# A change to a kernel

A Trainium2 kernel in raw Bass. Each change is traced through the code before it is run; then its result is given, and at the end why.

## The inputs

From the reference program:

~~~python
kernel_name = 'mk_decoder_preln_d1_seqx_r4_d61a82'
~~~

The reference program's inputs, by name, type and shape:

~~~text
x: float32 [8, 100, 256]
ctx_768: float32 [8, 361, 192]
L0_attn_a_logit: float32 [256]
L0_attn_W_dx: float32 [272, 256]
L0_attn_b_dx: float32 [256]
L0_attn_W_x: float32 [272, 256]
L0_attn_b_x: float32 [256]
L0_attn_W_gx: float32 [256, 256]
L0_attn_b_gx: float32 [256]
L0_attn_W_ga: float32 [256, 256]
L0_attn_b_ga: float32 [256]
L0_attn_W_o: float32 [256, 256]
L0_attn_b_o: float32 [256]
L0_xattn_Wq: float32 [256, 256]
L0_xattn_bq: float32 [256]
L0_xattn_Wk: float32 [192, 256]
L0_xattn_bk: float32 [256]
L0_xattn_Wv: float32 [192, 256]
L0_xattn_bv: float32 [256]
L0_xattn_Wo: float32 [256, 256]
L0_xattn_bo: float32 [256]
L0_ffn_Wg: float32 [256, 8]
L0_ffn_bg: float32 [8]
L0_ffn_W1: float32 [8, 256, 1024]
L0_ffn_b1: float32 [8, 1024]
L0_ffn_W2: float32 [8, 1024, 256]
L0_ffn_b2: float32 [8, 256]
~~~

## The kernel

This version passes the check below. Parts that the changes do not touch are left out, as marked.

~~~python
from contextlib import ExitStack
import concourse.bass as bass
import numpy as np
# ... lines 4 to 9 stand in the diff
AX = mybir.AxisListType
B, S, D = 8, 100, 256
C, DC = 361, 192
E, F, TOPK = 8, 1024, 2
PE_DIM = 16
CAP = -(-12 * B * S * TOPK // (10 * E))
HD = 32
EPS = 1e-5
P = 128
KD, KF = D // P, F // P
T = B * S
NG, GB = 2, B // 2
GT = GB * S
NC = 3
CR = -(-C // NC)
CP = NC * CR
CE = C + 1
DA = DC + 1
DB = DA - P
HR = CAP // 2
# ... lines 30 to 35 stand in the diff
C_LM = C_ID + P
# ... lines 37 to 44 stand in the diff
V_ALL = V_B1 + E * KF
R_PE, R_WX, R_WDX, R_BO = 0, S, S + D, S + 2 * D
R_ALL = S + 3 * D
L_X, L_DX, L_GX, L_GA, L_O = range(5)
A_WQ, A_WK, A_WV, A_WO = 0, D, D + DA, D + DA + DC
A_ALL = A_WO + D
def layer_kernel(nc, x, consts, vectors, rows, w_lru, w_att, y_turned, y_rows, wg, bg, w1, w2, b2,
                 xn_dram, out):
    with ExitStack() as ctx, ExitStack() as front:
        def sb(name, shape, dt=F32, where=ctx):
            return where.enter_context(nc.sbuf_tensor(name, shape, dt))
        def sem(name):
            return ctx.enter_context(nc.semaphore(name))
        bank = [ctx.enter_context(nc.psum_tensor(f"bank{i}", [P, 512], F32)) for i in range(8)]
        cst = sb("cst", [P, C_ALL])
        vec = sb("vec", [P, V_ALL])
        x_sb = sb("x_sb", [S, B, D])
        xn_sb = sb("xn_sb", [S, B, D])
        xnT = sb("xnT", [P, KD, T])
        stats = sb("stats", [S, B, 6])
        mv = sb("mv", [S, B, 2])
        veps = sb("veps", [S, B])
        rstd = sb("rstd", [S, B])
        pw = sb("pw", [P, B])
        b2_sb = sb("b2_sb", [HR, E, D])
        bg_sb = sb("bg_sb", [S, E])
# ... lines 71 to 83 left out
        wg_sb = fb("wg_sb", [P, KD, E])
        yT = fb("yT", [P, 2, B * CE])
        yr = fb("yr", [CR, B * NC, DC])
        nlog = fb("nlog", [P, 2])
        ae = fb("ae", [P, 2])
# ... lines 89 to 103 left out
        probs = fb("probs", [S, 2, CP])
# ... lines 105 to 110 left out
        split_slot(1)
        lg = sb("lg", [S, B, E])
        top = sb("top", [S, B, 8])
        topi = sb("topi", [S, B, 8], U32)
# ... lines 115 to 134 stand in the diff
        get_idx = sb("get_idx", [HR, NH], U32)
        xe = sb("xe", [HR, 2, 2, D])
        xeT_hi = [sb(f"xeT_hi{i}", [P, KD, CAP], F32R) for i in range(2)]
        xeT_lo = [sb(f"xeT_lo{i}", [P, KD, CAP], F32R) for i in range(2)]
        hid = sb("hid", [P, KF, CAP])
        hid_hi = [sb(f"hid_hi{i}", [P, KF, CAP], F32R) for i in range(2)]
        hid_lo = [sb(f"hid_lo{i}", [P, KF, CAP], F32R) for i in range(2)]
        y_sb = sb("y_sb", [HR, 2, 2, D])
        ident = cst[:, C_ID:C_ID + P]
        ones = cst[:, C_ONE:C_ONE + P]
        ld_x = [sem(f"ld_x{g}") for g in range(NG)]
        ld_small, ld_rows, ld_lru, ld_att, ld_yT, ld_yr, ld_moe = (
            sem(n) for n in ("ld_small", "ld_rows", "ld_lru", "ld_att", "ld_yT", "ld_yr", "ld_moe"))
        ld_raw = [sem(f"ld_raw{i}") for i in range(RAW)]
        st_xn, st_out = sem("st_xn"), sem("st_out")
        v_chain, a_chain, p_chain = sem("v_chain"), sem("a_chain"), sem("p_chain")
        var_ready, rstd_ready, xn_ready = sem("var_ready"), sem("rstd_ready"), sem("xn_ready")
        nlog_ready, elog_ready, ae_ready, sin_ready = (
            sem(n) for n in ("nlog_ready", "elog_ready", "ae_ready", "sin_ready"))
        pe_tabs, tabs_ready, xt_ready = sem("pe_tabs"), sem("tabs_ready"), sem("xt_ready")
        bvb_ready = sem("bvb_ready")
        pe_turn, turn0_ready, turn1_ready = sem("pe_turn"), sem("turn0_ready"), sem("turn1_ready")
        pe_xh, xh_ready = sem("pe_xh"), sem("xh_ready")
        pe_setup, setup_ready = sem("pe_setup"), sem("setup_ready")
        pe_gate, gate_ready, sq_ready, rt_ready = (
            sem(n) for n in ("pe_gate", "gate_ready", "sq_ready", "rt_ready"))
        gxh_ready, h_ready = sem("gxh_ready"), sem("h_ready")
        pe_x2, x2_ready, xb_ready = sem("pe_x2"), sem("x2_ready"), sem("xb_ready")
        pe_q, q0_ready, q1_ready = sem("pe_q"), sem("q0_ready"), sem("q1_ready")
        pad_ready = sem("pad_ready")
# ... lines 165 to 171 stand in the diff
        w_hi, w_lo = sem("w_hi"), sem("w_lo")
        got = [sem(f"got{i}") for i in range(2)]
        put = sem("put")
        pe_xeT, xe_hi, xe_lo = sem("pe_xeT"), sem("xe_hi"), sem("xe_lo")
        pe_hid, hid_ready, hid_hi_ready, hid_lo_ready = (
            sem(n) for n in ("pe_hid", "hid_ready", "hid_hi_ready", "hid_lo_ready"))
        pe_y, y_ready = sem("pe_y"), sem("y_ready")
        block = ctx.enter_context(nc.Block())
        def tok(g):
            return slice(g * GT, (g + 1) * GT)
        def row_tok(b):
            return slice(b * S, (b + 1) * S)
# ... lines 184 to 189 left out
        def split_of(u):
            hi, lo = ((w1_hi, w1_lo), (w2_hi, w2_lo))[u % 2]
            s = (u // 2) % 2
            flat = "p a b -> p (a b)"
            return hi[s][:, :, :].rearrange(flat), lo[s][:, :, :].rearrange(flat)
        @block.sync
        def _(sp):
            sp.dma_start(x_sb[:, 0:GB, :], x[:, 0:GB, :]).then_inc(ld_x[0], 16)
            sp.dma_start(cst[:, :], consts).then_inc(ld_small, 16)
# ... lines 199 to 203 left out
            sp.dma_start(wg_sb[:, :, :], wg).then_inc(ld_moe, 16)
            sp.dma_start(bg_sb[:, :], bg.to_broadcast([S, E])).then_inc(ld_moe, 16)
            sp.dma_start(b2_sb[:, :, :], b2.unsqueeze(0).to_broadcast([HR, E, D])).then_inc(ld_moe, 16)
            for u in range(RAW):
                raw_load(sp, u)
            sp.wait_ge(ld_moe, 48)
# ... lines 210 to 213 left out
            for g in range(NG):
                bs = slice(g * GB, (g + 1) * GB)
                sp.wait_ge(x3_ready, (g + 1) * GB)
                sp.dma_start(out[tok(g), :].rearrange("(b t) d -> t b d", t=S),
                             x_sb[:, bs, :]).then_inc(st_out, 16)
                sp.wait_ge(xn_ready, 2 * B + (g + 1) * GB)
                sp.dma_start(xn_dram[tok(g), :].rearrange("(b t) d -> t b d", t=S),
                             xn_sb[:, bs, :]).then_inc(st_xn, 16)
            for u in range(RAW + 2, 2 * E):
# ... lines 223 to 225 left out
        @block.gpsimd
        def _(pool):
            links = [0]
            def link(ins):
# ... lines 230 to 252 stand in the diff
                pool.wait_ge(xn_ready, (g + 1) * GB)
                pool.tensor_tensor(x_sb[:, bs, :], x_sb[:, bs, :],
                                   dxtab[:, :].unsqueeze(1).to_broadcast([S, GB, D]),
                                   ALU.add).then_inc(xt_ready, 1)
            for g in range(NG):
                for m in range(2):
                    pool.wait_ge(gate_ready, 4 * g + 2 * m + 2)
# ... lines 260 to 276 stand in the diff
                for j in range(2):
                    h = 2 * e + j
                    pool.indirect_dma_start(
                        xe[:, e % 2, j, :], None, xn_dram,
                        bass.IndirectOffsetOnAxis(ap=get_idx[:, h:h + 1], axis=0),
                        bounds_check=T - 1, oob_is_err=False).then_inc(got[e % 2], 16)
            def scatter_add(e):
                pool.wait_ge(put, 32 * e) if e else pool.wait_ge(st_out, 48)
                for j in range(2):
                    h = 2 * e + j
                    pool.wait_ge(y_ready, h + 1)
                    pool.indirect_dma_start(
# ... lines 289 to 291 left out
                        compute_op=ALU.add).then_inc(put, 16)
# ... lines 293 to 297 left out
            for e in range(E):
                if e + 3 < E:
                    gather(e + 3)
                scatter_add(e)
            pool.wait_ge(put, 32 * E)
        @block.scalar
        def _(act):
            links = [0]
            def link(ins):
                links[0] += 1
                ins.then_inc(a_chain, 1)
                act.wait_ge(a_chain, links[0])
# ... lines 310 to 315 stand in the diff
                    act.wait_ge(pe_hid if u % 2 == 0 else pe_y,
                                (4 if u % 2 == 0 else 2) * (u // 2 - 1))
                act.activation(split_of(u)[0], raw[u % RAW][:, :], ACT.Copy).then_inc(w_hi, 1)
            act.dma_start(rows_sb[:, :], rows).then_inc(ld_rows, 16)
# ... lines 320 to 322 left out
            act.activation(nlog[:, :], nlog[:, :], ACT.Exp).then_inc(elog_ready, 1)
            turn_evac(0, bank[1])
            turn_evac(1, bank[1])
# ... lines 326 to 330 left out
            act.activation(qbs[0:DB, 1:2], bank[6][0:DB, 401:402], ACT.Copy, scale=SCALE).then_inc(setup_ready, 1)
            act.wait_ge(pe_setup, 2)
            act.activation(wvo[:, 0, :], bank[7][:, 0:D], ACT.Copy).then_inc(setup_ready, 1)
            act.activation(wvo[0:DC - P, 1, :], bank[7][0:DC - P, D:2 * D], ACT.Copy).then_inc(setup_ready, 1)
            act.wait_ge(pe_setup, 3)
            act.activation(brow[:, :], bank[0][0:S, 0:D], ACT.Copy).then_inc(setup_ready, 2)
            for g in range(NG):
                for m in range(2):
# ... lines 339 to 346 left out
                    act.activation(rt[:, m, tok(g)], ga[:, m, tok(g)], ACT.Square,
                                   scale=ae[:, m:m + 1]).then_inc(sq_ready, 1)
            for n in range(4):
                act.wait_ge(sq_ready, n + 1)
                act.activation(rt[:, n % 2, tok(n // 2)], rt[:, n % 2, tok(n // 2)], ACT.Sqrt,
                               bias=1.0, scale=-1.0).then_inc(rt_ready, 1)
            w_high(0)
            w_high(1)
            for g in range(NG):
                turn_evac(2 + g, bank[1])
                act.wait_ge(pe_q, 2 * g + 2)
                act.activation(qT[0:DB, 1, tok(g)], bank[3][0:DB, 0:GT], ACT.Identity,
                               bias=qbs[0:DB, 1:2], scale=SCALE).then_inc(q1_ready, 1)
            act.wait_ge(pad_ready, 1)
            for b in range(B):
                act.wait_ge(nmax_ready, b + 1)
                if b >= 2:
                    act.wait_ge(pe_pT, b - 1)
                act.activation(probs[:, b % 2, 0:C], bank[4 + b % 2][0:S, 0:C], ACT.Exp,
                               bias=nmax[:, b:b + 1], accum_out=psums[:, b:b + 1]).then_inc(probs_ready, 1)
# ... lines 367 to 369 left out
                act.activation(pT[:, b % 2, :], bank[6][0:CR, 0:NC * S], ACT.Copy).then_inc(pT_ready, 1)
                act.wait_ge(pe_z, b + 1)
                if b >= 2:
                    act.wait_ge(pe_x3, b - 1)
# ... lines 374 to 385 stand in the diff
                    act.wait_ge(pe_hid, 4 * (e - 1))
                act.activation(xeT_hi[e % 2][:, :, :], bank[6 + e % 2][:, 0:KD * CAP],
                               ACT.Copy).then_inc(xe_hi, 1)
            def hidden(e):
                for f in range(KF):
# ... lines 391 to 393 left out
                    act.activation(hid[:, f, :], bank[f // 2][:, (f % 2) * CAP:(f % 2 + 1) * CAP],
                                   ACT.Gelu_apprx_tanh,
                                   bias=vec[:, V_B1 + e * KF + f:V_B1 + e * KF + f + 1]).then_inc(hid_ready, 1)
                    if f % 4 == 3:
# ... lines 398 to 400 left out
                        act.activation(hid_hi[e % 2][:, f - 3:f + 1, :], hid[:, f - 3:f + 1, :],
                                       ACT.Copy).then_inc(hid_hi_ready, 1)
            xe_high(0)
            xe_high(1)
            hidden(0)
# ... lines 406 to 416 stand in the diff
                g = n % 2
                for b in range(GB):
                    pe.wait_ge(xn_ready, B * (n // 2) + g * GB + b + 1)
                    for k in range(KD):
                        mm = pe.transpose(banks[k][:, row_tok(b)], xn_sb[:, g * GB + b, k * P:(k + 1) * P],
                                          ident[0:S, 0:S])
                        if b == GB - 1:
                            mm.then_inc(pe_turn, 1)
            def lru_mm(dst, w, m, rhs_of):
                for k in range(KD):
                    mm = pe.matmul(dst, wl[:, w, k, m * P:(m + 1) * P], rhs_of(k), start=k == 0, stop=k == KD - 1)
# ... lines 428 to 437 left out
            def xh_products(g):
                pe.wait_ge(turn0_ready, g + 1)
                pe.wait_ge(turn1_ready, g + 1)
                for m in range(2):
                    lru_mm(bank[2 + 2 * g + m][:, 0:GT], L_X, m, lambda k: xnT[:, k, tok(g)]).then_inc(pe_xh, 1)
# ... lines 443 to 450 left out
            for m, n in ((0, P), (1, DB)):
                for k in range(KD):
                    mm = pe.matmul(bank[6][0:n, 400 + m:401 + m], wa[:, k, A_WK + m * P:A_WK + m * P + n],
                                   vec[:, V_BQ + k:V_BQ + k + 1], start=k == 0, stop=k == KD - 1)
            mm.then_inc(pe_setup, 1)
            pe.wait_ge(tabs_ready, 3)
            for m, n in ((0, P), (1, DC - P)):
                for k in range(KD):
                    mm = pe.matmul(bank[7][0:n, m * D:(m + 1) * D], wa[:, k, A_WV + m * P:A_WV + m * P + n],
                                   wa[:, k, A_WO:A_WO + D], start=k == 0, stop=k == KD - 1)
            mm.then_inc(pe_setup, 1)
            pe.wait_ge(bvb_ready, 1)
            for k in range(KD):
# ... lines 464 to 470 stand in the diff
                    if j == 0:
                        pe.wait_ge(setup_ready, 5)
# ... lines 473 to 485 stand in the diff
                        mm = pe.matmul(bank[4 + pair][0:S, i * D:(i + 1) * D], xh[:, k, row_tok(2 * pair + i)],
# ... lines 487 to 492 stand in the diff
                if g == 1:
                    pe.wait_ge(q0_ready, 1)
                    pe.wait_ge(q1_ready, 1)
                for m, n in ((0, P), (1, DB)):
                    for k in range(KD):
                        mm = pe.matmul(bank[2 + m][0:n, 0:GT], m_sb[:, k, m * P:m * P + n], xnT[:, k, tok(g)],
                                       start=k == 0, stop=k == KD - 1)
                    mm.then_inc(pe_q, 1)
            def scores(b):
# ... lines 502 to 505 left out
                pe.wait_ge(q0_ready, b // GB + 1)
                pe.wait_ge(q1_ready, b // GB + 1)
                for m, n in ((0, P), (1, DB)):
                    mm = pe.matmul(bank[4 + b % 2][0:S, 0:CE], qT[0:n, m, row_tok(b)],
                                   yT[0:n, m, b * CE:(b + 1) * CE], start=m == 0, stop=m == 1)
                mm.then_inc(pe_score, 1)
            def turn_probs(b):
# ... lines 513 to 515 left out
                for c in range(NC):
                    mm = pe.transpose(bank[6][0:CR, c * S:(c + 1) * S], probs[:, b % 2, c * CR:(c + 1) * CR],
                                      ident[0:S, 0:S])
                mm.then_inc(pe_pT, 1)
            def mix(b):
# ... lines 521 to 523 left out
                for m, n in ((0, P), (1, DC - P)):
                    for c in range(NC):
                        mm = pe.matmul(bank[7][0:n, m * S:(m + 1) * S], yr[:, b * NC + c, m * P:m * P + n],
                                       pT[:, b % 2, c * S:(c + 1) * S], start=c == 0, stop=c == NC - 1)
                mm.then_inc(pe_z, 1)
            def project(b):
                pe.wait_ge(z_ready, b + 1)
                if b >= 2:
                    pe.wait_ge(x3_ready, b - 1)
                for m, n in ((0, P), (1, DC - P)):
# ... lines 534 to 579 stand in the diff
                pe.matmul(dst, a[0], b[1], start=False, stop=False)
                return pe.matmul(dst, a[1], b[0], start=False, stop=last)
            def turn_rows(e):
# ... lines 583 to 585 left out
                for k in range(KD):
                    for j in range(2):
                        mm = pe.transpose(bank[6 + e % 2][:, k * CAP + j * HR:k * CAP + (j + 1) * HR],
                                          xe[:, e % 2, j, k * P:(k + 1) * P], ident[0:HR, 0:HR])
                mm.then_inc(pe_xeT, 1)
            def up(e):
# ... lines 592 to 594 left out
                for f in range(KF):
                    if e >= 1 and f % 2 == 0:
                        pe.wait_ge(hid_ready, KF * (e - 1) + f + 2)
                    for k in range(KD):
                        fs = slice(f * P, (f + 1) * P)
                        mm = split_mm(bank[f // 2][:, (f % 2) * CAP:(f % 2 + 1) * CAP],
                                      (w1_hi[s][:, k, fs], w1_lo[s][:, k, fs]),
                                      (xeT_hi[s][:, k, :], xeT_lo[s][:, k, :]), k == 0, k == KD - 1)
                    if f % 2 == 1:
                        mm.then_inc(pe_hid, 1)
            def down(e):
                pe.wait_ge(w_lo, 2 * e + 2)
                s = e % 2
                for j in range(2):
# ... lines 609 to 611 left out
                    for f in range(KF):
                        if j == 0 and f % 4 == 0:
                            pe.wait_ge(hid_lo_ready, 2 * e + f // 4 + 1)
                        mm = split_mm(bank[4 + j][0:HR, 0:D], (hid_hi[s][:, f, hs], hid_lo[s][:, f, hs]),
                                      (w2_hi[s][:, f, :], w2_lo[s][:, f, :]), f == 0, f == KF - 1)
                    mm.then_inc(pe_y, 1)
# ... lines 618 to 620 left out
            for e in range(E):
                if e + 2 < E:
                    turn_rows(e + 2)
                if e + 1 < E:
# ... lines 625 to 627 left out
        def _(dve):
            links = [0]
            def link(ins):
# ... lines 631 to 647 stand in the diff
            def w_low(u, parts=1, part=0):
                n = KF * D // parts
                cols = slice(part * n, (part + 1) * n)
                dve.wait_ge(w_hi, u + 1)
                hi, lo = split_of(u)
# ... lines 653 to 666 stand in the diff
            dve.wait_ge(pe_tabs, 1)
            dve.tensor_scalar(dxtab[:, :], bank[7][0:S, D:2 * D], 0.5, None, ALU.mult).then_inc(tabs_ready, 1)
            for k in range(KD):
                ins = dve.tensor_copy(bvb[:, k, :], vec[:, V_BV + k:V_BV + k + 1].to_broadcast([P, S]))
            ins.then_inc(bvb_ready, 1)
            dve.wait_ge(sin_ready, 1)
            for m in range(2):
                dve.tensor_scalar(xtab[:, m, :], bank[7][:, m * S:(m + 1) * S], s_in[:, m:m + 1], None,
                                  ALU.mult).then_inc(tabs_ready, 1)
            dve.wait_ge(tabs_ready, 3)
            for g in range(NG):
                if g == 1:
                    turn_evac(1, bank[0])
                for m in range(2):
                    dve.wait_ge(pe_xh, 2 * g + m + 1)
                    dve.scalar_tensor_tensor(
# ... lines 683 to 685 left out
                        ALU.mult, ALU.add).then_inc(xh_ready, 1)
            for g in range(NG):
                for m in range(2):
# ... lines 689 to 691 left out
                    link(dve.tensor_scalar(a, a, ae[:, m:m + 1], None, ALU.mult))
                    dve.memset(a[:, 0:GT:S], 0.0)
                    dve.wait_ge(gxh_ready, n + 1)
                    dve.wait_ge(rt_ready, n + 1)
                    link(dve.tensor_tensor(gx[:, m, tok(g)], gx[:, m, tok(g)], rt[:, m, tok(g)], ALU.mult))
# ... lines 697 to 715 stand in the diff
                                  ALU.add, ALU.mult).then_inc(q0_ready, 1)
            def row_max(b):
                dve.wait_ge(pe_score, b + 1)
                dve.tensor_reduce(nmax[:, b:b + 1], bank[4 + b % 2][0:S, 0:C], AX.X, ALU.max,
                                  negate=True).then_inc(nmax_ready, 1)
            def x3_evac(b):
                dve.wait_ge(pe_x3, b + 1)
                dve.wait_ge(xb_ready, b // GB + 1)
                link(dve.reciprocal(rsum[:, b:b + 1], psums[:, b:b + 1]))
# ... lines 725 to 757 stand in the diff
                                 topi[:, :, 0:TOPK].rearrange("p b k -> p k b")))
            dve.tensor_tensor(hot[:, :, :], chosen[:, :].unsqueeze(1).to_broadcast([S, E, KB]),
                              cst[0:S, C_EXP:C_EXP + E * KB].rearrange("p (e k) -> p e k", e=E),
# ... lines 761 to 795 stand in the diff
                    "p (k r) -> p k r", k=KD), xeT_hi[e % 2][:, :, :].bitcast(F32), ALU.subtract).then_inc(xe_lo, 1)
            def hidden_low(e):
                for n in range(2):
                    fs = slice(4 * n, 4 * n + 4)
                    dve.wait_ge(hid_hi_ready, 2 * e + n + 1)
                    dve.tensor_tensor(hid_lo[e % 2][:, fs, :], hid[:, fs, :], hid_hi[e % 2][:, fs, :].bitcast(F32),
                                      ALU.subtract).then_inc(hid_lo_ready, 1)
            def y_rows_out(e):
                for j in range(2):
# ... lines 805 to 809 left out
                    link(dve.tensor_tensor(yo, bank[4 + j][0:HR, 0:D], b2_sb[:, e, :], ALU.add))
                    dve.tensor_scalar(yo, yo, slot_gate[:, h:h + 1], None, ALU.mult).then_inc(y_ready, 1)
            w_low(2)
# ... lines 813 to 827 stand in the diff
    div = np.exp(np.arange(0, PE_DIM, 2, dtype=np.float32) * np.float32(-np.log(10000.0) / PE_DIM))
    pe = np.zeros((S, PE_DIM), np.float32)
    pe[:, 0::2] = np.sin(at * div)
    pe[:, 1::2] = np.cos(at * div)
    return (pe / np.float32(10) / np.float32(10)).T
def constants():
    c = np.zeros((P, C_ALL), np.float32)
    row = np.arange(P)
    c[:, C_ID:C_ID + P] = np.eye(P)
    c[:, C_LM:C_LM + S] = (row[:, None] < np.arange(S)[None]) - 1.0
# ... lines 838 to 844 stand in the diff
def kernel(**inputs):
    import numpy as _np
    import concourse.bacc as _bacc
# ... lines 848 to 852 left out
    def cols(w):
        return w.reshape(-1, P).T
# ... lines 855 to 897 left out
~~~

## The check

Each version is built for the chip and then run in the instruction-level simulator with its race detector on. The run must end, and the outputs must be finite and agree with the reference within bounds. A version can fail by a data race, a semaphore race, a deadlock, NaN or inf, wrong values, a read of memory that it has not written, or a refusal by the build. The simulator fills memory that was never written with NaN and refuses most reads of bytes that still belong to an earlier tile. The race detector takes semaphore waits and drains, with what follows from them, as order. Queue order serves between TensorE's matmuls and transposes, except in the row-tile case below; on another engine it does not order a compute instruction's write after an earlier compute instruction's read, whatever the distance. It also counts as data races, when nothing orders them, two engines on one PSUM bank and 32-partition quadrant, reads included; two matmuls from different row tiles of one tiling mode into one bank and quadrant; and two Pool instructions in which different Q7 cores both read or both write the same 16 partitions, the cores being counted from each operand's start partition. A wait on an engine's compute instruction covers its earlier compute instructions. Most reads of SBUF or PSUM bytes last written under another tensor's name are refused, padding included.

## Change 1, to the kernel above

~~~diff
--- before.py
+++ after.py
@@ -4,6 +4,7 @@
 from concourse import mybir
 F32 = mybir.dt.float32
 F32R = mybir.dt.float32r
+BF16 = mybir.dt.bfloat16
 U32 = mybir.dt.uint32
 ALU = mybir.AluOpType
 ACT = mybir.ActivationFunctionType
@@ -30,6 +31,7 @@
 NH = 2 * E
 KB = TOPK * B
 OUT_ROWS = T + CAP
+NQ = 5
 RAW = 4
 SCALE = 1.0 / float(np.sqrt(HD))
 C_ID = 0
@@ -37,8 +39,9 @@
 C_ONE = C_LM + S
 C_MASK = C_ONE + P
 C_EXP = C_MASK + P
-C_TOK = C_EXP + P
-C_ROW = C_TOK + KB
+C_TOKH = C_EXP + P
+C_TOKL = C_TOKH + KB
+C_ROW = C_TOKL + KB
 C_SPARE = C_ROW + HR
 C_ALL = C_SPARE + NH
 V_LOGIT, V_BGX, V_BGA, V_BQ, V_BV, V_B1 = 0, 2, 4, 6, 8, 10
@@ -115,20 +118,23 @@
         dlog = sb("dlog", [S, B])
         e2 = sb("e2", [S, B])
         den = sb("den", [S, B])
-        gate = sb("gate", [S, TOPK, B])
+        gate = sb("gate", [S, KB])
         chosen = sb("chosen", [S, KB])
-        hot = sb("hot", [S, E, KB])
+        hot = sb("hot", [S, E, KB], BF16)
         cum = sb("cum", [S, E * KB])
         pos = sb("pos", [S, E * KB])
-        kept = sb("kept", [S, E, KB])
+        kept = sb("kept", [S, E, KB], BF16)
         posk = sb("posk", [S, E, KB])
         own = sb("own", [S, KB])
-        low = sb("low", [S, KB])
-        ishi = sb("ishi", [S, KB])
-        hoth = sb("hoth", [S, KB, E, 2])
-        tokv = sb("tokv", [S, KB])
-        rhs = sb("rhs", [S, KB, 2, NH])
-        hotl = sb("hotl", [S, KB, HR])
+        low = sb("low", [S, KB], BF16)
+        ishi = sb("ishi", [S, KB], BF16)
+        hoth = sb("hoth", [S, E, 2, KB], BF16)
+        tokq = sb("tokq", [S, NQ, KB], BF16)
+        rhs = sb("rhs", [S, NQ, NH, KB], BF16)
+        hotl = sb("hotl", [S, HR, KB], BF16)
+        rows_b = sb("rows_b", [S, HR, KB], BF16)
+        lm_b = sb("lm_b", [S, S], BF16)
+        one_b = sb("one_b", [S, S], BF16)
         slot_gate = sb("slot_gate", [HR, NH])
         slot_tok = sb("slot_tok", [HR, NH])
         put_idx = sb("put_idx", [HR, NH], U32)
@@ -165,7 +171,9 @@
         pe_score, nmax_ready, probs_ready = sem("pe_score"), sem("nmax_ready"), sem("probs_ready")
         pe_pT, pT_ready, pe_z, z_ready = sem("pe_pT"), sem("pT_ready"), sem("pe_z"), sem("z_ready")
         pe_x3, x3_ready = sem("pe_x3"), sem("x3_ready")
-        pe_logits, dlog_ready, e2_ready = sem("pe_logits"), sem("dlog_ready"), sem("e2_ready")
+        pe_turn3, turn3_ready, pe_logits, lg_ready = (
+            sem(n) for n in ("pe_turn3", "turn3_ready", "pe_logits", "lg_ready"))
+        dlog_ready, e2_ready = sem("dlog_ready"), sem("e2_ready")
         hot_ready, pe_count, map_ready, pe_map = (
             sem(n) for n in ("hot_ready", "pe_count", "map_ready", "pe_map"))
         idx_ready = sem("idx_ready")
@@ -230,23 +238,24 @@
                 links[0] += 1
                 ins.then_inc(p_chain, 1)
                 pool.wait_ge(p_chain, links[0])
-            def rstd_pair(n):
-                pr = slice(2 * (n % 4), 2 * (n % 4) + 2)
-                pool.wait_ge(var_ready, n + 1)
-                link(pool.tensor_scalar(veps[:, pr], mv[:, pr, 1], EPS, None, ALU.add))
-                pool.tensor_tensor(rstd[:, pr], veps[:, pr], pw[0:S, 0:2], ALU.pow).then_inc(rstd_ready, 1)
-            pool.memset(probs[:, :, C:CP], 0.0).then_inc(pad_ready, 1)
+            def rstd_of(layer, b):
+                pool.wait_ge(var_ready, B * layer + b + 1)
+                link(pool.tensor_scalar(veps[:, b:b + 1], mv[:, b, 1:2], EPS, None, ALU.add))
+                pool.tensor_tensor(rstd[:, b:b + 1], veps[:, b:b + 1], pw[0:S, 0:1], ALU.pow).then_inc(rstd_ready, 1)
+            link(pool.memset(pw[:, :], -0.5))
             link(pool.memset(half[:, :], 0.5))
-            link(pool.memset(pw[:, :], -0.5))
-            for n in range(4):
-                rstd_pair(n)
             pool.wait_ge(ld_small, 32)
             pool.tensor_scalar(nlog[:, :], vec[:, V_LOGIT:V_LOGIT + 2], -1.0, 80.0,
                                ALU.mult, ALU.min).then_inc(nlog_ready, 1)
+            for b in range(GB):
+                rstd_of(0, b)
             pool.wait_ge(ae_ready, 1)
             link(pool.tensor_tensor(s_in[:, :], ae[:, :], ae[:, :], ALU.mult))
             link(pool.tensor_scalar(s_in[:, :], s_in[:, :], -1.0, 1.0, ALU.mult, ALU.add))
             pool.tensor_tensor(s_in[:, :], s_in[:, :], half[:, :], ALU.pow).then_inc(sin_ready, 1)
+            for b in range(GB, B):
+                rstd_of(0, b)
+            pool.memset(probs[:, :, C:CP], 0.0).then_inc(pad_ready, 1)
             pool.wait_ge(tabs_ready, 3)
             for g in range(NG):
                 bs = slice(g * GB, (g + 1) * GB)
@@ -260,17 +269,17 @@
                     pool.wait_ge(xh_ready, 2 * g + m + 1)
                     pool.tensor_tensor(gx[:, m, tok(g)], gx[:, m, tok(g)], xh[:, m, tok(g)],
                                        ALU.mult).then_inc(gxh_ready, 1)
+            for b in range(B):
+                rstd_of(1, b)
             for g in range(NG):
-                for n in range(2):
-                    rstd_pair(4 + 2 * g + n)
                 bs = slice(g * GB, (g + 1) * GB)
                 pool.wait_ge(xn_ready, B + (g + 1) * GB)
                 pool.wait_ge(setup_ready, 5)
                 pool.tensor_tensor(x_sb[:, bs, :], x_sb[:, bs, :],
                                    brow[:, :].unsqueeze(1).to_broadcast([S, GB, D]),
                                    ALU.add).then_inc(xb_ready, 1)
-            for n in range(4):
-                rstd_pair(8 + n)
+            for b in range(B):
+                rstd_of(2, b)
             def gather(e):
                 if e >= 2:
                     pool.wait_ge(pe_xeT, e - 1)
@@ -310,6 +319,11 @@
             def turn_evac(n, src):
                 act.wait_ge(pe_turn, 2 * n + 2)
                 act.activation(xnT[:, 1, tok(n % 2)], src[:, 0:GT], ACT.Copy).then_inc(turn1_ready, 1)
+            def turn_pair_evac(p):
+                act.wait_ge(pe_turn3, p + 1)
+                act.activation(xnT[:, :, 2 * p * S:2 * (p + 1) * S],
+                               bank[2 + p % 2][:, 0:2 * KD * S].rearrange("p (k t) -> p k t", k=KD),
+                               ACT.Copy).then_inc(turn3_ready, 1)
             def w_high(u):
                 act.wait_ge(ld_raw[u % RAW], 16 * (u // RAW + 1))
                 if u >= 4:
@@ -374,12 +388,14 @@
                 act.activation(zT[:, b % 2, 0, :], bank[7][:, 0:S], ACT.Copy)
                 act.activation(zT[0:DC - P, b % 2, 1, :], bank[7][0:DC - P, S:2 * S],
                                ACT.Copy).then_inc(z_ready, 1)
-            for g in range(NG):
-                turn_evac(4 + g, bank[3])
+                if b >= 4 and b % 2 == 0:
+                    turn_pair_evac(b // 2 - 2)
+            turn_pair_evac(2)
+            turn_pair_evac(3)
             act.wait_ge(dlog_ready, 1)
             act.activation(e2[:, :], dlog[:, :], ACT.Exp).then_inc(e2_ready, 1)
+            act.wait_ge(pe_logits, 4)
             w_high(2)
-            w_high(3)
             def xe_high(e):
                 act.wait_ge(pe_xeT, e + 1)
                 if e >= 2:
@@ -406,11 +422,12 @@
             for e in range(E):
                 if e + 2 < E:
                     xe_high(e + 2)
+                if e + 1 < E:
+                    w_high(2 * (e + 1) + 1)
+                if e + 2 < E:
                     w_high(2 * (e + 2))
                 if e + 1 < E:
                     hidden(e + 1)
-                if e + 2 < E:
-                    w_high(2 * (e + 2) + 1)
         @block.tensor
         def _(pe):
             def turn(n, banks):
@@ -464,7 +481,7 @@
                 pe.matmul(bank[0][0:S, 0:D], bvb[:, k, :], wa[:, k, A_WO:A_WO + D], start=k == 0, stop=False)
             pe.matmul(bank[0][0:S, 0:D], ones[0:1, 0:S], rows_sb[0:1, R_BO:R_BO + D],
                       start=False, stop=True).then_inc(pe_setup, 1)
-            for g in range(NG):
+            def gate_products(g):
                 pe.wait_ge(xh_ready, 2 * g + 2)
                 for i, (w, m) in enumerate(((L_GA, 0), (L_GX, 0), (L_GA, 1), (L_GX, 1))):
                     j = 4 * g + i
@@ -473,13 +490,13 @@
                     if j >= 4:
                         pe.wait_ge(gate_ready, j - 3)
                     lru_mm(bank[i][:, 0:GT], w, m, lambda k: xh[:, k, tok(g)]).then_inc(pe_gate, 1)
-            for pair in range(4):
+            def dx_products(pair):
                 for i in range(2):
                     for k in range(KD):
                         pe.matmul(bank[4 + pair][0:S, i * D:(i + 1) * D], xnT[:, k, row_tok(2 * pair + i)],
                                   wl[:, L_DX, k, :], start=(i == 0 and k == 0), stop=False,
                                   skip_group_check=True)
-            for pair in range(4):
+            def h_products(pair):
                 pe.wait_ge(h_ready, 2 * (pair // 2) + 2)
                 for i in range(2):
                     for k in range(KD):
@@ -487,6 +504,13 @@
                                        wl[:, L_O, k, :], start=False, stop=(i == 1 and k == KD - 1),
                                        skip_group_check=True)
                 mm.then_inc(pe_x2, 1)
+            gate_products(0)
+            gate_products(1)
+            for g in range(NG):
+                dx_products(2 * g)
+                dx_products(2 * g + 1)
+                h_products(2 * g)
+                h_products(2 * g + 1)
             def q_products(g):
                 pe.wait_ge(turn0_ready, 3 + g)
                 pe.wait_ge(turn1_ready, 3 + g)
@@ -534,46 +558,62 @@
                     mm = pe.matmul(bank[b % 2][0:S, 0:D], zT[0:n, b % 2, m, :], wvo[0:n, m, :],
                                    start=m == 0, stop=m == 1)
                 mm.then_inc(pe_x3, 1)
+            def turn3(p):
+                if p < 2:
+                    pe.wait_ge(q0_ready, 2)
+                    pe.wait_ge(q1_ready, 2)
+                else:
+                    pe.wait_ge(lg_ready, p - 1)
+                for i in range(2):
+                    pe.wait_ge(xn_ready, 2 * B + 2 * p + i + 1)
+                    for k in range(KD):
+                        c = (k * 2 + i) * S
+                        mm = pe.transpose(bank[2 + p % 2][:, c:c + S], xn_sb[:, 2 * p + i, k * P:(k + 1) * P],
+                                          ident[0:S, 0:S])
+                mm.then_inc(pe_turn3, 1)
+            def logits(p):
+                pe.wait_ge(ld_moe, 48)
+                pe.wait_ge(turn3_ready, p + 1)
+                for i in range(2):
+                    for k in range(KD):
+                        c = 2 * KD * S + i * E
+                        mm = pe.matmul(bank[2 + p % 2][0:S, c:c + E], xnT[:, k, row_tok(2 * p + i)], wg_sb[:, k, :],
+                                       start=k == 0, stop=k == KD - 1)
+                mm.then_inc(pe_logits, 1)
             pe.wait_ge(gate_ready, 8)
             turn(2, bank[0:2])
             q_products(0)
             pe.wait_ge(ld_yT, 16)
             scores(0)
             scores(1)
-            turn(3, bank[0:2])
-            q_products(1)
             pe.wait_ge(ld_yr, 16)
             for b in range(B):
                 turn_probs(b)
                 if b + 2 < B:
                     scores(b + 2)
                 mix(b)
+                if b == 0:
+                    turn(3, bank[0:2])
+                    q_products(1)
                 if b >= 1:
                     project(b - 1)
-                if b == 6:
-                    pe.wait_ge(q0_ready, 2)
-                    pe.wait_ge(q1_ready, 2)
-                    turn(4, bank[2:4])
+                if b >= 4 and b % 2 == 0:
+                    turn3(b // 2 - 2)
+                if b >= 5 and b % 2 == 1:
+                    logits((b - 5) // 2)
             project(B - 1)
-            pe.wait_ge(turn0_ready, 5)
-            pe.wait_ge(turn1_ready, 5)
-            turn(5, bank[2:4])
-            pe.wait_ge(ld_moe, 48)
-            pe.wait_ge(turn0_ready, 6)
-            pe.wait_ge(turn1_ready, 6)
-            for b in range(B):
-                for k in range(KD):
-                    mm = pe.matmul(bank[4][0:S, b * E:(b + 1) * E], xnT[:, k, row_tok(b)], wg_sb[:, k, :],
-                                   start=k == 0, stop=k == KD - 1)
-            mm.then_inc(pe_logits, 1)
+            turn3(2)
+            logits(2)
+            turn3(3)
+            logits(3)
             pe.wait_ge(hot_ready, 1)
             hots = hot[:, :, :].rearrange("p e k -> p (e k)")
-            pe.matmul(bank[5][0:S, 0:P], cst[0:S, C_LM:C_LM + S], hots, start=True, stop=True)
-            pe.matmul(bank[5][0:S, P:2 * P], ones[0:S, 0:S], hots, start=True, stop=True).then_inc(pe_count, 1)
+            pe.matmul(bank[5][0:S, 0:P], lm_b[:, :], hots, start=True, stop=True)
+            pe.matmul(bank[5][0:S, P:2 * P], one_b[:, :], hots, start=True, stop=True).then_inc(pe_count, 1)
             pe.wait_ge(map_ready, 1)
             for n in range(KB):
-                mm = pe.matmul(bank[4][0:HR, 0:2 * NH], hotl[:, n, :],
-                               rhs[:, n, :, :].rearrange("p q h -> p (q h)"), start=n == 0, stop=n == KB - 1)
+                mm = pe.matmul(bank[4][0:HR, 0:NQ * NH], hotl[:, :, n],
+                               rhs[:, :, :, n].rearrange("p q h -> p (q h)"), start=n == 0, stop=n == KB - 1)
             mm.then_inc(pe_map, 1)
             def split_mm(dst, a, b, first, last):
                 pe.matmul(dst, a[0], b[0], start=first, stop=False)
@@ -631,17 +671,13 @@
                 links[0] += 1
                 ins.then_inc(v_chain, 1)
                 dve.wait_ge(v_chain, links[0])
-            def ln_stats(layer, pair):
-                for b in (2 * pair, 2 * pair + 1):
-                    link(dve.bn_stats(stats[:, b, :], x_sb[:, b, :]))
-                    ins = dve.bn_aggr(mv[:, b, :], stats[:, b, :])
-                ins.then_inc(var_ready, 1)
-                dve.wait_ge(var_ready, 4 * layer + pair + 1)
-            def ln_scale(layer, pair):
-                dve.wait_ge(rstd_ready, 4 * layer + pair + 1)
-                for b in (2 * pair, 2 * pair + 1):
-                    dve.tensor_scalar(xn_sb[:, b, :], x_sb[:, b, :], mv[:, b, 0:1], rstd[:, b:b + 1],
-                                      ALU.subtract, ALU.mult).then_inc(xn_ready, 1)
+            def ln_stats(layer, b):
+                link(dve.bn_stats(stats[:, b, :], x_sb[:, b, :]))
+                dve.bn_aggr(mv[:, b, :], stats[:, b, :]).then_inc(var_ready, 1)
+            def ln_scale(layer, b):
+                dve.wait_ge(rstd_ready, B * layer + b + 1)
+                dve.tensor_scalar(xn_sb[:, b, :], x_sb[:, b, :], mv[:, b, 0:1], rstd[:, b:b + 1],
+                                  ALU.subtract, ALU.mult).then_inc(xn_ready, 1)
             def turn_evac(n, src):
                 dve.wait_ge(pe_turn, 2 * n + 1)
                 dve.tensor_copy(xnT[:, 0, tok(n % 2)], src[:, 0:GT]).then_inc(turn0_ready, 1)
@@ -653,14 +689,15 @@
                 ins = dve.tensor_tensor(lo[:, cols], raw[u % RAW][:, cols], hi[:, cols].bitcast(F32), ALU.subtract)
                 if part == parts - 1:
                     ins.then_inc(w_lo, 1)
-            for pair in range(4):
-                if pair % 2 == 0:
-                    dve.wait_ge(ld_x[pair // 2], 16)
-                ln_stats(0, pair)
-                if pair >= 1:
-                    ln_scale(0, pair - 1)
-            ln_scale(0, 3)
-            turn_evac(0, bank[0])
+            for b in range(B + 1):
+                if b % GB == 0 and b < B:
+                    dve.wait_ge(ld_x[b // GB], 16)
+                if b < B:
+                    ln_stats(0, b)
+                if b >= 1:
+                    ln_scale(0, b - 1)
+                if b == GB + 1:
+                    turn_evac(0, bank[0])
             dve.wait_ge(elog_ready, 1)
             link(dve.tensor_scalar(nlog[:, :], nlog[:, :], 1.0, None, ALU.add))
             dve.reciprocal(ae[:, :], nlog[:, :]).then_inc(ae_ready, 1)
@@ -697,19 +734,14 @@
                     dve.wait_ge(pe_gate, 4 * g + 4)
                     dve.tensor_tensor_scan(xh[:, m, tok(g)], a, gx[:, m, tok(g)], 0.0,
                                            ALU.mult, ALU.add).then_inc(h_ready, 1)
-            for pair in range(4):
+            def x2_evac(pair):
                 dve.wait_ge(pe_x2, pair + 1)
                 dve.wait_ge(xt_ready, pair // 2 + 1)
                 xp = x_sb[:, 2 * pair:2 * pair + 2, :].rearrange("p b d -> p (b d)")
                 dve.scalar_tensor_tensor(xp, bank[4 + pair][0:S, :], 0.5, xp,
                                          ALU.mult, ALU.add).then_inc(x2_ready, 1)
                 dve.wait_ge(x2_ready, pair + 1)
-                ln_stats(1, pair)
-                if pair >= 1:
-                    ln_scale(1, pair - 1)
-            ln_scale(1, 3)
-            for g in range(NG):
-                turn_evac(2 + g, bank[0])
+            def q_evac(g):
                 dve.wait_ge(pe_q, 2 * g + 1)
                 dve.wait_ge(setup_ready, 1)
                 dve.tensor_scalar(qT[:, 0, tok(g)], bank[2][:, 0:GT], qb[:, 0:1], SCALE,
@@ -725,33 +757,65 @@
                 dve.scalar_tensor_tensor(x_sb[:, b, :], bank[b % 2][0:S, 0:D], rsum[:, b:b + 1], x_sb[:, b, :],
                                          ALU.mult, ALU.add).then_inc(x3_ready, 1)
                 dve.wait_ge(x3_ready, b + 1)
-                if b % 2 == 1:
-                    ln_stats(2, b // 2)
+                ln_stats(2, b)
+            def best(p):
+                pr = slice(2 * p, 2 * p + 2)
+                dve.wait_ge(pe_logits, p + 1)
+                c = 2 * KD * S
+                dve.tensor_tensor(lg[:, pr, :], bank[2 + p % 2][0:S, c:c + 2 * E].rearrange("p (b e) -> p b e", e=E),
+                                  bg_sb[:, :].unsqueeze(1).to_broadcast([S, 2, E]), ALU.add).then_inc(lg_ready, 1)
+                dve.wait_ge(lg_ready, p + 1)
+                dve.max(top[:, 2 * p, :], lg[:, 2 * p, :])
+                link(dve.max(top[:, 2 * p + 1, :], lg[:, 2 * p + 1, :]))
+                for b in (2 * p, 2 * p + 1):
+                    dve.max_index(topi[:, b, :], top[:, b, :], lg[:, b, :])
+            x2_evac(0)
+            ln_stats(1, 0)
+            ln_stats(1, 1)
+            x2_evac(1)
+            ln_scale(1, 0)
+            ln_stats(1, 2)
+            ln_scale(1, 1)
+            ln_stats(1, 3)
+            ln_scale(1, 2)
+            ln_scale(1, 3)
+            x2_evac(2)
+            turn_evac(2, bank[0])
+            ln_stats(1, 4)
+            ln_stats(1, 5)
+            x2_evac(3)
+            q_evac(0)
+            ln_scale(1, 4)
+            ln_stats(1, 6)
+            ln_scale(1, 5)
+            ln_stats(1, 7)
             row_max(0)
+            ln_scale(1, 6)
+            ln_scale(1, 7)
             row_max(1)
             for b in range(B):
-                w_low(b // 4, 4, b % 4)
+                if b == 1:
+                    turn_evac(3, bank[0])
+                    q_evac(1)
                 if b + 2 < B:
                     row_max(b + 2)
+                w_low(b // 4, 4, b % 4)
+                if b >= 2:
+                    ln_scale(2, b - 2)
                 if b >= 1:
                     x3_evac(b - 1)
-                    if b % 2 == 0:
-                        pass
-                    elif b >= 3:
-                        ln_scale(2, (b - 3) // 2)
-                if b == 7:
-                    turn_evac(4, bank[2])
+                if b >= 6 and b % 2 == 0:
+                    best(b // 2 - 3)
+            ln_scale(2, B - 2)
             x3_evac(B - 1)
-            ln_scale(2, 3)
-            turn_evac(5, bank[2])
-            dve.wait_ge(pe_logits, 1)
-            link(dve.tensor_tensor(lg[:, :, :], bank[4][0:S, 0:B * E].rearrange("p (b e) -> p b e", e=E),
-                                   bg_sb[:, :].unsqueeze(1).to_broadcast([S, B, E]), ALU.add))
-            for b in range(B):
-                ins = dve.max(top[:, b, :], lg[:, b, :])
-            link(ins)
-            for b in range(B):
-                dve.max_index(topi[:, b, :], top[:, b, :], lg[:, b, :])
+            best(1)
+            ln_scale(2, B - 1)
+            best(2)
+            dve.tensor_copy(lm_b[:, :], cst[0:S, C_LM:C_LM + S])
+            dve.tensor_copy(one_b[:, :], cst[0:S, C_ONE:C_ONE + S])
+            dve.tensor_copy(tokq[:, 0, :], cst[0:S, C_TOKH:C_TOKH + KB])
+            dve.tensor_copy(rows_b[:, :, :], cst[0:S, C_ROW:C_ROW + HR].unsqueeze(2).to_broadcast([S, HR, KB]))
+            best(3)
             dve.tensor_tensor(dlog[:, :], top[:, :, 1], top[:, :, 0], ALU.subtract).then_inc(dlog_ready, 1)
             dve.wait_ge(dlog_ready, 1)
             link(dve.tensor_copy(chosen[:, :].rearrange("p (k b) -> p k b", k=TOPK),
@@ -761,35 +825,42 @@
                               ALU.is_equal).then_inc(hot_ready, 1)
             dve.wait_ge(e2_ready, 1)
             link(dve.tensor_scalar(den[:, :], e2[:, :], 1.0, None, ALU.add))
-            link(dve.reciprocal(gate[:, 0, :], den[:, :]))
-            link(dve.tensor_tensor(gate[:, 1, :], gate[:, 0, :], e2[:, :], ALU.mult))
+            link(dve.reciprocal(gate[:, 0:B], den[:, :]))
+            link(dve.tensor_tensor(gate[:, B:2 * B], gate[:, 0:B], e2[:, :], ALU.mult))
+            for n in range(3):
+                link(dve.tensor_copy(tokq[:, 2 + n, :], gate[:, :]))
+                if n < 2:
+                    link(dve.tensor_tensor(gate[:, :], gate[:, :], tokq[:, 2 + n, :], ALU.subtract))
             dve.wait_ge(pe_count, 1)
             link(dve.tensor_tensor_scan(cum[:, :], cst[0:S, C_MASK:C_MASK + E * KB], bank[5][0:S, P:2 * P], 0.0,
                                         ALU.mult, ALU.add))
             link(dve.tensor_tensor(pos[:, :], bank[5][0:S, 0:P], cum[:, :], ALU.add))
             flat = "p e k -> p (e k)"
-            link(dve.scalar_tensor_tensor(kept[:, :, :].rearrange(flat), pos[:, :], float(CAP),
-                                          hot[:, :, :].rearrange(flat), ALU.is_lt, ALU.mult))
-            link(dve.tensor_tensor(posk[:, :, :].rearrange(flat), pos[:, :], kept[:, :, :].rearrange(flat), ALU.mult))
+            dve.scalar_tensor_tensor(kept[:, :, :].rearrange(flat), pos[:, :], float(CAP),
+                                     hot[:, :, :].rearrange(flat), ALU.is_lt, ALU.mult)
+            link(dve.tensor_tensor(posk[:, :, :].rearrange(flat), pos[:, :], hot[:, :, :].rearrange(flat), ALU.mult))
             link(dve.tensor_reduce(own[:, :], posk[:, :, :].rearrange("p e k -> p k e"), AX.X, ALU.add))
+            dve.tensor_tensor(tokq[:, 1, :], cst[0:S, C_TOKL:C_TOKL + KB], own[:, :], ALU.subtract)
             link(dve.tensor_scalar(ishi[:, :], own[:, :], float(HR), None, ALU.is_ge))
             link(dve.scalar_tensor_tensor(low[:, :], ishi[:, :], -float(HR), own[:, :], ALU.mult, ALU.add))
-            dve.tensor_tensor(hotl[:, :, :], low[:, :].unsqueeze(2).to_broadcast([S, KB, HR]),
-                              cst[0:S, C_ROW:C_ROW + HR].unsqueeze(1).to_broadcast([S, KB, HR]), ALU.is_equal)
-            keptk = kept[:, :, :].rearrange("p e k -> p k e")
-            link(dve.tensor_tensor(hoth[:, :, :, 1], keptk, ishi[:, :].unsqueeze(2).to_broadcast([S, KB, E]), ALU.mult))
-            dve.tensor_tensor(hoth[:, :, :, 0], keptk, hoth[:, :, :, 1], ALU.subtract)
-            link(dve.tensor_tensor(tokv[:, :], cst[0:S, C_TOK:C_TOK + KB], own[:, :], ALU.subtract))
-            hoths = hoth[:, :, :, :].rearrange("p k e j -> p k (e j)")
-            dve.tensor_tensor(rhs[:, :, 0, :], hoths, tokv[:, :].unsqueeze(2).to_broadcast([S, KB, NH]), ALU.mult)
-            dve.tensor_tensor(rhs[:, :, 1, :], hoths,
-                              gate[:, :, :].rearrange("p k b -> p (k b)").unsqueeze(2).to_broadcast([S, KB, NH]),
+            dve.tensor_tensor(hotl[:, :, :], low[:, :].unsqueeze(1).to_broadcast([S, HR, KB]), rows_b[:, :, :],
+                              ALU.is_equal)
+            link(dve.tensor_tensor(hoth[:, :, 1, :], kept[:, :, :], ishi[:, :].unsqueeze(1).to_broadcast([S, E, KB]),
+                                   ALU.mult))
+            link(dve.tensor_tensor(hoth[:, :, 0, :], kept[:, :, :], hoth[:, :, 1, :], ALU.subtract))
+            dve.tensor_tensor(rhs[:, :, :, :],
+                              hoth[:, :, :, :].rearrange("p e j k -> p (e j) k").unsqueeze(1).to_broadcast([S, NQ, NH, KB]),
+                              tokq[:, :, :].unsqueeze(2).to_broadcast([S, NQ, NH, KB]),
                               ALU.mult).then_inc(map_ready, 1)
             dve.wait_ge(pe_map, 1)
-            link(dve.tensor_tensor(slot_tok[:, :], bank[4][0:HR, 0:NH], cst[0:HR, C_SPARE:C_SPARE + NH], ALU.add))
+            qcol = [bank[4][0:HR, q * NH:(q + 1) * NH] for q in range(NQ)]
+            link(dve.tensor_tensor(slot_tok[:, :], qcol[0], cst[0:HR, C_SPARE:C_SPARE + NH], ALU.add))
+            link(dve.tensor_tensor(slot_tok[:, :], qcol[1], slot_tok[:, :], ALU.add))
             dve.tensor_scalar(get_idx[:, :], slot_tok[:, :], float(T - 1), None, ALU.min).then_inc(idx_ready, 1)
             dve.tensor_copy(put_idx[:, :], slot_tok[:, :]).then_inc(idx_ready, 1)
-            dve.tensor_copy(slot_gate[:, :], bank[4][0:HR, NH:2 * NH])
+            link(dve.tensor_copy(slot_gate[:, :], qcol[2]))
+            link(dve.tensor_tensor(slot_gate[:, :], qcol[3], slot_gate[:, :], ALU.add))
+            dve.tensor_tensor(slot_gate[:, :], qcol[4], slot_gate[:, :], ALU.add)
             def xe_low(e):
                 dve.wait_ge(xe_hi, e + 1)
                 dve.tensor_tensor(xeT_lo[e % 2][:, :, :], bank[6 + e % 2][:, 0:KD * CAP].rearrange(
@@ -813,15 +884,15 @@
             xe_low(0)
             xe_low(1)
             hidden_low(0)
-            w_low(3)
             for e in range(E):
                 if e + 2 < E:
                     xe_low(e + 2)
+                if e + 1 < E:
+                    w_low(2 * (e + 1) + 1)
+                if e + 2 < E:
                     w_low(2 * (e + 2))
                 if e + 1 < E:
                     hidden_low(e + 1)
-                if e + 2 < E:
-                    w_low(2 * (e + 2) + 1)
                 y_rows_out(e)
 def position_features():
     at = np.arange(S, dtype=np.float32)[:, None]
@@ -838,7 +909,9 @@
     c[:, C_ONE:C_ONE + P] = 1.0
     c[:, C_MASK:C_MASK + P] = np.arange(P) % KB != 0
     c[:, C_EXP:C_EXP + P] = np.arange(P) // KB
-    c[:, C_TOK:C_TOK + KB] = (np.arange(KB) % B)[None] * S + row[:, None] - T
+    token = (np.arange(KB) % B)[None] * S + row[:, None] - T
+    c[:, C_TOKH:C_TOKH + KB] = token // 4 * 4
+    c[:, C_TOKL:C_TOKL + KB] = token % 4
     c[:, C_ROW:C_ROW + HR] = np.arange(HR)
     c[:, C_SPARE:C_SPARE + NH] = T + row[:, None] + HR * (np.arange(NH) % 2)[None]
     return c
~~~

### Trace

1. Hunks in order.
 - Constants: `BF16`, `NQ = 5`; `C_TOK` becomes `C_TOKH`, `C_TOKL`.
 - Buffers: `gate` becomes [S, KB]; `hot`, `kept`, `low`, `ishi`, `hoth`, `rhs`, `hotl` become bf16; `tokq`, `rows_b`, `lm_b`, `one_b` are new; `tokv` goes.
 - Semaphores: `pe_turn3`, `turn3_ready`, `lg_ready` are new; `pe_logits` now counts to 4.
 - Pool: `rstd_pair` becomes `rstd_of(layer, b)`, one `rstd_ready` each. Layer 0 is split into two halves around the `s_in` chain; the `probs` pad memset moves later.
 - ScalarE: `turn_pair_evac` from banks 2/3; the `w_high` order changes.
 - TensorE: gate, dx and h products are regrouped; `turn(3)` and `q_products(1)` move into the b loop; `turn3` and `logits` run in pairs; count and map matmuls are bf16.
 - VectorE: `ln_stats` and `ln_scale` per b; new layer 0, layer 1 and layer 2 schedules; `best(p)`; bf16 routing arithmetic.
 - Host: the token constant is split into a multiple of 4 and a remainder.

2. Token split. With T = 800, `token` for rows 0..99 runs from -800 to -1. `token // 4 * 4` is 4 times at most 200 in size, which bf16's 8 significant bits hold exactly. `tokq[:, 1, :]` is 0..3 minus `own`. CAP = 240, so a kept slot gives -239..3, exact. The sum with `C_SPARE` = T + own returns the token. Overflowing positions have `kept` = 0. The values hold.

3. Map shapes. `hotl[:, :, n]` is [100, 120] and `rhs[:, :, :, n]` has q step 256 and h step 16, so (q h) folds to 80 columns of one step. Output `bank[4][0:HR, 0:80]` fits one bank. Both operands of the count matmuls are bf16 (`lm_b`, `one_b`, `hots`), with values 0, -1 and 1 and fp32 sums in PSUM. Each new name is written on VectorE before use: `lm_b`, `one_b`, `rows_b` and `tokq[:, 0, :]` before `best(3)`, whose links cover them; `hot_ready` and `map_ready` come later still.

4. `kept` loses its link. Does a read follow unordered? `posk` now reads `hot`, not `kept`, and the link on `posk` covers the earlier `kept` write before `hoth` reads it.

5. Layer 0 statistics on the Pool side, in program order: `link(pool.memset(pw[:, :], -0.5))`, `half`, `pool.wait_ge(ld_small, 32)`, the `nlog` op with `nlog_ready`, then `for b in range(GB): rstd_of(0, b)`, GB = 4. Each waits `var_ready >= b + 1` and raises `rstd_ready` by one. After b = 3, `rstd_ready` is 4. The next instruction is `pool.wait_ge(ae_ready, 1)`. Only past it and the `s_in` chain comes `for b in range(GB, B): rstd_of(0, b)`.

6. The VectorE side runs `for b in range(B + 1)`.
 - b = 0: waits `ld_x[0]`, `ln_stats(0, 0)`, `var_ready` 1.
 - b = 1: `ln_stats(0, 1)`, `var_ready` 2; `ln_scale(0, 0)` waits `rstd_ready >= 1`, met by Pool.
 - b = 4: waits `ld_x[1]`, `ln_stats(0, 4)`, `var_ready` 5; `ln_scale(0, 3)` waits `rstd_ready >= 4`, met by the fourth `rstd_of`.
 - b = 5: `ln_stats(0, 5)`, `var_ready` 6; `ln_scale(0, 4)` executes `dve.wait_ge(rstd_ready, B * layer + b + 1)`, that is 5.

7. Question: who raises `rstd_ready` to 5? Only `rstd_of(0, 4)`, behind `pool.wait_ge(ae_ready, 1)`. Who raises `ae_ready`? `dve.reciprocal(ae[:, :], nlog[:, :]).then_inc(ae_ready, 1)`, on VectorE. Its position is after the loop: `dve.wait_ge(elog_ready, 1)` has the indentation of `for b in range(B + 1)`, not of its body. So VectorE must leave the loop, through trips 5 to 8, before it writes `ae`.

8. Could VectorE pass the wait another way? Each engine runs its own instruction stream and they meet only through semaphores, as the Trainium skill's architecture overview says; a wait in VectorE's stream therefore holds the later `reciprocal`. `ae` itself is the result of that `reciprocal` on `nlog`, after ScalarE's `Exp` with `elog_ready`, so no earlier producer of `ae_ready` makes sense. The ScalarE lines left out near it are not needed for this: the printed producer is the one that pairs with `ae_ready`, and the only wait printed on it asks for 1.

9. The old order compared: Pool ran all four `rstd_pair(n)` of layer 0 before `pool.wait_ge(ae_ready, 1)`, so VectorE finished all its layer 0 scaling first. The new split inserts the `ae_ready` wait between halves without moving the `ae` ops into VectorE's loop. The cycle is VectorE `ln_scale(0, 4)` → Pool `rstd_of(0, 4)` → Pool wait on `ae_ready` → VectorE `reciprocal` → VectorE `ln_scale(0, 4)`. No timing avoids it.

10. Is anything met earlier? Before the stop, `mv` is read by Pool after `var_ready`, and by `ln_scale` after `rstd_ready`, which follows it. The pad memset of `probs` after the cycle is never reached. `pw[0:S, 0:1]` is written and linked first. Pool operands all start at partition 0, so the cores match.

11. Remaining places. `lg_ready` guards reuse of banks 2/3: `turn3(2)` waits `lg_ready >= 1`, `turn3(3)` waits 2, and `best(0)`, `best(1)` raise them. `rhs` is one `tensor_tensor` over three free dims with zero-step broadcasts; its output is contiguous. `best` takes only one input from PSUM, and so do the in-place `slot_tok` and `slot_gate` sums. These raise no build refusal on the printed lines.

12. Weighing: the cycle of steps 5 to 9 is certain on every schedule and stands at the very start, in layer 0, ahead of all the routing changes. The forecast is that VectorE stops waiting for `rstd_ready` = 5 with it at 4, Pool stops waiting for `ae_ready` = 1, the other engines drain behind them, and the run never ends.

Verdict before the run: it deadlocks (chance of passing: 2 in 100).

### Result

The version deadlocked.

~~~text
DeadlockException: Deadlock detected!
simulate(): machine quiescent with 37 timeline(s) still parked — deadlock:
  core 0 I-139: parked on SemWait { wait: SyncWait { sync_type: semaphore, id: 123, ant_name: Some("ae_ready"), wait_mode: sem_ge_imm, wait_value: Some(1), wait_reg: None }, receive_overhead_ns: 35 }
  core 0 I-2154: parked on SemWait { wait: SyncWait { sync_type: semaphore, id: 119, ant_name: Some("rstd_ready"), wait_mode: sem_ge_imm, wait_value: Some(5), wait_reg: None }, receive_overhead_ns: 7 }
[cut]
~~~

## Trying a fix

Steps 5 to 7 hold: I-139 waits `ae_ready` 1, I-2154 `rstd_ready` 5; the message is cut. Pool must finish layer 0 first. Same slip: ScalarE's `turn_evac(3, bank[1])` precedes every Exp, while `turn(3)` follows `turn_probs(0)`, which likely waits `probs_ready`; ScalarE's second half must follow trip 0.

~~~diff
--- before.py
+++ after.py
@@ -248,5 +248,5 @@
             pool.tensor_scalar(nlog[:, :], vec[:, V_LOGIT:V_LOGIT + 2], -1.0, 80.0,
                                ALU.mult, ALU.min).then_inc(nlog_ready, 1)
-            for b in range(GB):
+            for b in range(B):
                 rstd_of(0, b)
             pool.wait_ge(ae_ready, 1)
@@ -254,6 +254,4 @@
             link(pool.tensor_scalar(s_in[:, :], s_in[:, :], -1.0, 1.0, ALU.mult, ALU.add))
             pool.tensor_tensor(s_in[:, :], s_in[:, :], half[:, :], ALU.pow).then_inc(sin_ready, 1)
-            for b in range(GB, B):
-                rstd_of(0, b)
             pool.memset(probs[:, :, C:CP], 0.0).then_inc(pad_ready, 1)
             pool.wait_ge(tabs_ready, 3)
@@ -367,9 +365,10 @@
             w_high(0)
             w_high(1)
-            for g in range(NG):
+            def q_evac(g):
                 turn_evac(2 + g, bank[1])
                 act.wait_ge(pe_q, 2 * g + 2)
                 act.activation(qT[0:DB, 1, tok(g)], bank[3][0:DB, 0:GT], ACT.Identity,
                                bias=qbs[0:DB, 1:2], scale=SCALE).then_inc(q1_ready, 1)
+            q_evac(0)
             act.wait_ge(pad_ready, 1)
             for b in range(B):
@@ -389,4 +388,6 @@
                 act.activation(zT[0:DC - P, b % 2, 1, :], bank[7][0:DC - P, S:2 * S],
                                ACT.Copy).then_inc(z_ready, 1)
+                if b == 0:
+                    q_evac(1)
                 if b >= 4 and b % 2 == 0:
                     turn_pair_evac(b // 2 - 2)
~~~

`rstd_ready` reaches 8 before Pool waits for `ae_ready`, so VectorE leaves its loop. ScalarE then evacuates the second query half after `z_ready` of b = 0, matching TensorE's order and VectorE's b = 1; `turn1_ready` reaches 4 and `q1_ready` 2 before `scores(4)`. All counts stay the same. The remaining risk is a race or an order in left-out lines, first exercised once both cycles are gone, or a fault in the bf16 routing. Chance of passing: 80 in 100.

The patched version passed the check.

The run confirms that the two changes together leave no deadlock and that the check passes; neither was run alone, and the patched version was not run on a chip. The Pool hunks cure the printed cycle but give up the change's split of layer 0 around the `s_in` chain. The ScalarE hunks keep the change's order on TensorE; that they were needed rests on a guess at the waits left out of `turn_probs`. The try's "precedes every Exp" is not true of the `Exp` on `nlog`, which raises `elog_ready`: it stands earlier in ScalarE's stream.

## Why change 1 failed

A split producer loop may wait on its consumer's engine only if the items raised before that wait carry the consumer up to its signal. Here the consumer needs all eight items first, and the first half gives four. The passing kernel ran all four `rstd_pair(n)` of layer 0 before `pool.wait_ge(ae_ready, 1)`, and that order protected these lines.

A chip would hang too: each engine follows its own stream and meets the others only through semaphores, and the Trainium skill's page on debugging hangs lists unsatisfiable waits as a cause.

The trace in hindsight. The forecast was right, and by the real cause: steps 5 to 9 give the cycle. Step 11 is incomplete: it checks `lg_ready`, `rhs` and `best`, but not the moved `turn(3)` and `q_products(1)` on TensorE. There, `turn_probs(0)` precedes both, while ScalarE's unchanged `for g in range(NG)` loop waits for `pe_turn` 8 and `pe_q` 4 before any `probs` activation. If `turn_probs` waits on `probs_ready` (its waits are left out), this is a second cycle. It is likely but was not seen in a run, since the patched version mended both places at once, with `q_evac(1)` at b = 0.

To carry over. When a per-item producer loop is split around a wait on another engine, count how many items that engine's stream consumes before it signals, and check that the first half supplies them. When one engine's work moves into a later loop, check that its partner does not wait for that work before it raises what the loop needs to reach it.
